# A change to a kernel

A Trainium2 kernel in Tile for eight cores. Each change is traced through the code before it is run; then its result is given, and at the end why.

## The inputs

From the reference program:

~~~python
kernel_name = 'mk_adaln_d1_jaxref_r8_7e6d00'
_drawn_inputs = setup_float32
def setup_float32(seed: int=0):
    np.random.seed(seed)
    _w = jnp.asarray
    def _L0_attn_setup():
        import jax, jax.numpy as jnp
        import numpy as np
        B, S, D = (8, 256, 128)
        EPS = 1e-07
        def _loc_weights(steps):
            idx = jnp.arange(steps)
            location = jnp.abs(idx[None, :] - idx[:, None]).astype(jnp.float32)
            lw = 1.0 / (location + EPS) * (location != 0).astype(jnp.float32)
            return lw
        key = jax.random.key(0)
        kx, kw = jax.random.split(key)
        x = jax.random.normal(kx, (B, S, D), dtype=jnp.float32)
        limit = float(np.sqrt(6.0 / (D + D)))
        W = jax.random.uniform(kw, (D, D), dtype=jnp.float32, minval=-limit, maxval=limit)
        b = jnp.zeros((D,), dtype=jnp.float32)
        return {'x': x, 'W': W, 'b': b}
    _L0_attn_in = _L0_attn_setup()
    def _L0_ffn_setup():
        import jax, jax.numpy as jnp
        import numpy as np
        D_MODEL, D_FF, N_EXPERTS, TOP_K = (128, 512, 8, 2)
        BATCH, SEQ = (2, 256)
        key = jax.random.key(0)
        ks = jax.random.split(key, 10)
        s = 0.02
        return {'x': jax.random.normal(ks[0], (BATCH, SEQ, D_MODEL), jnp.float32), 'Wg': jax.random.normal(ks[1], (D_MODEL, N_EXPERTS), jnp.float32) * s, 'W1': jax.random.normal(ks[2], (N_EXPERTS, D_MODEL, D_FF), jnp.float32) * s, 'b1': jnp.zeros((N_EXPERTS, D_FF), jnp.float32), 'W2': jax.random.normal(ks[3], (N_EXPERTS, D_FF, D_MODEL), jnp.float32) * s, 'b2': jnp.zeros((N_EXPERTS, D_MODEL), jnp.float32), 'Ws1': jax.random.normal(ks[4], (D_MODEL, D_FF), jnp.float32) * s, 'bs1': jnp.zeros((D_FF,), jnp.float32), 'Ws2': jax.random.normal(ks[5], (D_FF, D_MODEL), jnp.float32) * s, 'bs2': jnp.zeros((D_MODEL,), jnp.float32)}
    _L0_ffn_in = _L0_ffn_setup()
    _L0_c = _w((lambda *s: np.random.randn(*s).astype(np.float32) * 0.05)(8, 128))
    _L0_wmod = _w((lambda *s: np.random.randn(*s).astype(np.float32) * 0.05)(128, 6 * 128) * 128 ** (-0.5))
    _d = {'L0_attn_x': _L0_attn_in['x'], 'L0_attn_W': _L0_attn_in['W'], 'L0_attn_b': _L0_attn_in['b'], 'L0_ffn_Wg': _L0_ffn_in['Wg'], 'L0_ffn_W1': _L0_ffn_in['W1'], 'L0_ffn_b1': _L0_ffn_in['b1'], 'L0_ffn_W2': _L0_ffn_in['W2'], 'L0_ffn_b2': _L0_ffn_in['b2'], 'L0_ffn_Ws1': _L0_ffn_in['Ws1'], 'L0_ffn_bs1': _L0_ffn_in['bs1'], 'L0_ffn_Ws2': _L0_ffn_in['Ws2'], 'L0_ffn_bs2': _L0_ffn_in['bs2'], 'L0_c': _L0_c, 'L0_wmod': _L0_wmod}
    _x0 = _d['L0_attn_x']
    _d['L0_attn_x'] = jax.random.normal(jax.random.fold_in(jax.random.key(0), 1), (8, 1024, 128), dtype=_x0.dtype)
    del _x0
    return _d
def setup_float32(seed=0):
    import zlib
    import numpy as np
    out = dict(_drawn_inputs(seed))
    spreads = {'L0_attn_b': (0.0, 0.8),
     'L0_ffn_b1': (0.0, 0.8),
     'L0_ffn_b2': (0.0, 0.462),
     'L0_ffn_bs1': (0.0, 0.8),
     'L0_ffn_bs2': (0.0, 0.336)}
    factors = {'L0_attn_W': 8.0,
     'L0_ffn_Wg': 2.872,
     'L0_ffn_W1': 5.207,
     'L0_ffn_W2': 4.073,
     'L0_ffn_Ws1': 3.706,
     'L0_ffn_Ws2': 2.849}
    for name, (base, spread) in spreads.items():
        noise = np.random.default_rng([zlib.crc32(name.encode()), seed]).standard_normal(out[name].shape)
        drawn = base * np.exp(spread * noise) if base else spread * noise
        out[name] = jnp.asarray(drawn.astype(out[name].dtype))
    for name, factor in factors.items():
        out[name] = (out[name] * factor).astype(out[name].dtype)
    return out
def setup_inputs():
    return {k: jnp.asarray(v).astype(jnp.bfloat16) for k, v in setup_float32(0).items()}
~~~

## The kernel

This version passes the check below.

~~~python
from contextlib import ExitStack
import ml_dtypes
import numpy as np
import concourse.bass as bass
from concourse import mybir
from concourse.libnrt import (
    PhysicalAddress,
    get_dma_mask_from_physical,
    logical_to_physical_core_id,
)
F32 = mybir.dt.float32
BF = mybir.dt.bfloat16
I32 = mybir.dt.int32
ALU = mybir.AluOpType
AF = mybir.ActivationFunctionType
ET = mybir.EngineType
EIGHT = ("core_a", "core_b", "hbm")
def input_shard_spec():
    return {"L0_attn_x": (EIGHT, None, None), "L0_c": (EIGHT, None)}
def kernel(tc, ins, outs):
    nc = tc.nc
    out = outs[0]
    x, W, b = ins["L0_attn_x"], ins["L0_attn_W"], ins["L0_attn_b"]
    Wg, W1, b1 = ins["L0_ffn_Wg"], ins["L0_ffn_W1"], ins["L0_ffn_b1"]
    W2, b2 = ins["L0_ffn_W2"], ins["L0_ffn_b2"]
    Ws1, bs1 = ins["L0_ffn_Ws1"], ins["L0_ffn_bs1"]
    Ws2, bs2 = ins["L0_ffn_Ws2"], ins["L0_ffn_bs2"]
    c, wmod = ins["L0_c"], ins["L0_wmod"]
    P = 128
    J = 8
    E = 8
    NQ = 4
    V, G, A, T = nc.vector, nc.gpsimd, nc.scalar, nc.tensor
    with ExitStack() as st:
        cp = st.enter_context(tc.tile_pool(name="const", bufs=1))
        wk = st.enter_context(tc.tile_pool(name="work", bufs=2))
        dp = st.enter_context(tc.tile_pool(name="dram", bufs=2, space=bass.MemoryType.DRAM))
        ps = st.enter_context(tc.tile_pool(name="psum", bufs=2, space=bass.MemoryType.PSUM))
        A.preload_act_table(AF.Tanh)
        K = 2 * J - 1
        dist = np.abs(8 * (np.arange(P)[:, None, None] - np.arange(P)[None, None, :])
                      - (np.arange(K)[None, :, None] - 7)).astype(np.float32)
        table = np.zeros((P, K + 2, P), np.float32)
        table[:, 2:] = (np.float32(1) / (dist + np.float32(1e-7))) * (dist != 0)
        table[:, 0] = np.eye(P)
        table[:, 1] = -np.eye(P)
        cdram = nc.inline_tensor(table.astype(ml_dtypes.bfloat16), name="loc_table")
        cst = cp.tile([P, K + 2, P], BF, name="cst")
        ident, negI = cst[:, 0, :], cst[:, 1, :]
        xt = cp.tile([P, J, P], BF, name="xt")
        xv = x[0].rearrange("(p j) d -> p j d", j=J)
        ccol = cp.tile([P, 1], BF, name="ccol")
        wm = cp.tile([P, 768], BF, name="wm")
        Wsb = cp.tile([P, P], BF, name="Wsb")
        bcol = cp.tile([P, 1], BF, name="bcol")
        nc.sync.dma_start(out=xt[:, 0:4, :], in_=xv[:, 0:4, :])
        nc.scalar.dma_start(out=ccol[:], in_=c.rearrange("o d -> d o"), allow_slow_non_contiguous=True)
        nc.scalar.dma_start(out=wm[:], in_=wmod[:, :])
        nc.sync.dma_start(out=xt[:, 4:8, :], in_=xv[:, 4:8, :])
        nc.sync.dma_start(out=cst[:, 0:11, :], in_=cdram[:, 0:11, :])
        nc.scalar.dma_start(out=Wsb[:], in_=W[:, :])
        nc.scalar.dma_start(out=bcol[:], in_=b.rearrange("(d o) -> d o", o=1), allow_slow_non_contiguous=True)
        nc.sync.dma_start(out=cst[:, 11:, :], in_=cdram[:, 11:, :])
        W1r = cp.tile([P, E + 1, 512], BF, name="W1r")
        W2r = cp.tile([P, E + 1, 4, P], BF, name="W2r")
        Wgr = cp.tile([P, E], BF, name="Wgr")
        b1r = cp.tile([1, E + 1, 512], BF, name="b1r")
        b2r = cp.tile([E + 1, P], BF, name="b2r")
        nc.sync.dma_start(out=Wgr[:], in_=Wg[:, :])
        nc.sync.dma_start(out=W1r[:, 0, :], in_=Ws1[:, :])
        nc.sync.dma_start(out=b1r[:, 0:1, :], in_=bs1.rearrange("(a b f) -> a b f", a=1, b=1))
        nc.sync.dma_start(out=b1r[:, 1:, :], in_=b1.rearrange("(a e) f -> a e f", a=1))
        nc.sync.dma_start(out=W1r[:, 1:5, :], in_=W1[0:4].rearrange("e d f -> d e f"))
        nc.sync.dma_start(out=W1r[:, 5:9, :], in_=W1[4:8].rearrange("e d f -> d e f"))
        nc.sync.dma_start(out=W2r[:, 0, :, :], in_=Ws2.rearrange("(k f) d -> f k d", f=P))
        nc.sync.dma_start(out=b2r[0:E, :], in_=b2[:, :])
        nc.sync.dma_start(out=b2r[E:E + 1, :], in_=bs2.rearrange("(a f) -> a f", a=1))
        for e in range(0, E, 4):
            nc.sync.dma_start(out=W2r[:, 1 + e:5 + e, :, :].rearrange("f e k d -> f (e k) d"),
                              in_=W2[e:e + 4].rearrange("e (k f) d -> f (e k) d", f=P))
        with tc.manual_schedule(engines={ET.PE, ET.Activation, ET.DVE, ET.Pool}):
            ones = cp.tile([P, P], F32, name="ones")
            zer = cp.tile([P, P], F32, name="zer")
            V.memset(ones[:], 1.0)
            V.memset(zer[:], 0.0)
            mhalf = cp.tile([P, 4], F32, name="mhalf")
            V.memset(mhalf[:], -0.5)
            identf = cp.tile([P, P], F32, name="identf")
            G.affine_select(out=identf[:], in_=ones[:], pattern=[[-1, P]], compare_op=ALU.is_equal,
                            fill=0.0, base=0, channel_multiplier=1)
            M1 = cp.tile([P, P], F32, name="M1")
            G.affine_select(out=M1[:, 0:127], in_=zer[:, 0:127], pattern=[[0, 127]], compare_op=ALU.not_equal,
                            fill=-1.0, base=-127, channel_multiplier=1)
            G.memset(M1[:, 127:128], 0.0)
            G.tensor_tensor(out=M1[:, 0:127], in0=M1[:, 0:127], in1=identf[:, 0:127], op=ALU.add)
            e127 = cp.tile([1, P], BF, name="e127")
            V.memset(e127[:], 0.0)
            V.memset(e127[:, 127:128], 1.0)
            iota8 = cp.tile([P, E], F32, name="iota8")
            G.iota(out=iota8[:], pattern=[[1, E]], base=0, channel_multiplier=0,
                   allow_small_or_imprecise_dtypes=True)
            def ln_stats(src, n, tag):
                stt = wk.tile([P, n, 6], F32, name="stt", tag=f"stt{tag}")
                mv = wk.tile([P, n, 2], F32, name="mv", tag=f"mv{tag}")
                for i, s in enumerate(src):
                    V.bn_stats(out=stt[:, i, :], in_=s)
                for i in range(n):
                    V.bn_aggr(out=mv[:, i, :], in_=stt[:, i, :])
                rs = wk.tile([P, n], F32, name="rs", tag=f"rs{tag}")
                V.tensor_scalar(out=rs[:], in0=mv[:, :, 1], scalar1=1e-5, scalar2=None, op0=ALU.add)
                G.tensor_tensor(out=rs[:], in0=rs[:], in1=mhalf[:, 0:n], op=ALU.pow)
                return mv, rs
            n1 = cp.tile([P, J, P], BF, name="n1")
            vt = cp.tile([P, J, P + 1], BF, name="vt")
            V.memset(vt[:, :, P:P + 1], 1.0)
            hT = cp.tile([P, J * P], BF, name="hT")
            xT = cp.tile([P, J * P], BF, name="xT")
            xs = cp.tile([P, J, P], F32, name="xs")
            bc32 = cp.tile([P, 1], F32, name="bc32")
            tps, xps = {}, {}
            def normalize(js, mv, rs):
                for i, j in enumerate(js):
                    V.tensor_scalar(out=n1[:, j, :], in0=xt[:, j, :], scalar1=mv[:, i, 0:1], scalar2=rs[:, i:i + 1],
                                    op0=ALU.subtract, op1=ALU.mult)
            def flip(h):
                tp = ps.tile([P, 4, P], BF, name="tp", tag="hid", bufs=5)
                for i in range(4):
                    T.transpose(tp[:, i, :], n1[:, 4 * h + i, :], ident)
                A.activation(out=hT[:, 512 * h:512 * h + 512], in_=tp[:].rearrange("p a b -> p (a b)"),
                             func=AF.Identity, scale=ca_c, bias=sa_c)
            def project(lo, hi):
                xp = ps.tile([P, 512], F32, name="xp", tag="hid", bufs=5)
                T.matmul(xp[:, 0:hi - lo], lhsT=Wsb[:], rhs=hT[:, lo:hi], start=True, stop=True)
                A.activation(out=xT[:, lo:hi], in_=xp[:, 0:hi - lo], func=AF.Identity, bias=bc32[:, 0:1])
            th = cp.tile([P, 1], F32, name="th")
            A.activation(out=th[:], in_=ccol[:], func=AF.Tanh, scale=0.5)
            mva, rsa = ln_stats([xt[:, j, :] for j in range(4)], 4, "a")
            sg = cp.tile([P, 1], F32, name="sg")
            V.tensor_scalar(out=sg[:], in0=th[:], scalar1=0.5, scalar2=0.5, op0=ALU.mult, op1=ALU.add)
            sl = cp.tile([P, 1], F32, name="sl")
            V.tensor_tensor(out=sl[:], in0=sg[:], in1=ccol[:], op=ALU.mult)
            hiB = cp.tile([P, P], BF, name="hiB")
            loB = cp.tile([P, P], BF, name="loB")
            V.tensor_scalar(out=hiB[:], in0=ones[:], scalar1=sl[:, 0:1], scalar2=None, op0=ALU.mult)
            lo = cp.tile([P, 1], F32, name="lo")
            V.tensor_tensor(out=lo[:], in0=sl[:], in1=hiB[:, 0:1], op=ALU.subtract)
            V.tensor_scalar(out=loB[:], in0=ones[:], scalar1=lo[:, 0:1], scalar2=None, op0=ALU.mult)
            mcp = ps.tile([P, 8], F32, name="mcp", tag="hid", bufs=5)
            cols = [0, 1, 3, 4]
            for n, j in enumerate(cols):
                T.matmul(mcp[:, n:n + 1], lhsT=wm[:, j * P:(j + 1) * P], rhs=hiB[:, 0:1], start=(n == 0), stop=False,
                         skip_group_check=True)
            for n, j in enumerate(cols):
                T.matmul(mcp[:, n:n + 1], lhsT=wm[:, j * P:(j + 1) * P], rhs=loB[:, 0:1], start=False, stop=(n == 3),
                         skip_group_check=True)
            mbp = ps.tile([P, 512], F32, name="mbp", tag="hid", bufs=5)
            for n, w in enumerate((hiB, loB)):
                T.matmul(mbp[:, 0:384], lhsT=w[:], rhs=wm[:, 0:384], start=(n == 0), stop=False, skip_group_check=True)
                T.matmul(mbp[:, 384:512], lhsT=w[:], rhs=wm[:, 640:768], start=False, stop=(n == 1),
                         skip_group_check=True)
            mB = cp.tile([P, 512], F32, name="mB")
            A.copy(out=mB[:], in_=mbp[:])
            mag = cp.tile([P, 256], F32, name="mag")
            A.activation(out=mag[:], in_=mbp[:, 256:512], func=AF.Abs)
            mvb, rsb = ln_stats([xt[:, j, :] for j in range(4, 8)], 4, "a")
            normalize(range(4), mva, rsa)
            mc = cp.tile([P, 4], F32, name="mc")
            V.tensor_copy(out=mc[:], in_=mcp[:, 0:4])
            V.tensor_scalar(out=mc[:, 1:4:2], in0=mc[:, 1:4:2], scalar1=1.0, scalar2=None, op0=ALU.add)
            sa_c, ca_c, sb_c, cb_c = (mc[:, i:i + 1] for i in range(4))
            V.tensor_copy(out=bc32[:], in_=bcol[:])
            AT32 = cp.tile([P, P], F32, name="AT32")
            AT = cp.tile([P, P], BF, name="AT")
            G.tensor_scalar(out=AT32[:], in0=M1[:], scalar1=cb_c, scalar2=None, op0=ALU.mult)
            G.tensor_copy(out=AT32[:, 127:128], in_=sb_c)
            G.tensor_copy(out=AT[:], in_=AT32[:])
            flip(0)
            project(0, 256)
            normalize(range(4, 8), mvb, rsb)
            flip(1)
            g2 = mB[:, 256:512]
            sgn = cp.tile([P, 256], F32, name="sgn")
            V.tensor_scalar(out=sgn[:], in0=g2, scalar1=0.0, scalar2=2.0, op0=ALU.is_ge, op1=ALU.mult)
            V.tensor_scalar(out=mag[:], in0=mag[:], scalar1=0.25, scalar2=None, op0=ALU.max)
            V.scalar_tensor_tensor(out=g2, in0=sgn[:], scalar=-1.0, in1=mag[:], op0=ALU.add, op1=ALU.mult)
            gaB, gbB = mB[:, 256:384], mB[:, 384:512]
            gvB = cp.tile([P, P], BF, name="gvB")
            V.scalar_tensor_tensor(out=gvB[:], in0=mB[:, 128:256], scalar=1.0, in1=gaB, op0=ALU.add, op1=ALU.mult)
            for h in range(2):
                sl4 = slice(4 * h, 4 * h + 4)
                V.tensor_tensor(out=vt[:, sl4, 0:P], in0=n1[:, sl4, :],
                                in1=gvB[:].unsqueeze(1).to_broadcast([P, 4, P]), op=ALU.mult)
            saB = cp.tile([P, P], F32, name="saB")
            G.tensor_tensor(out=saB[:], in0=mB[:, 0:128], in1=gaB, op=ALU.mult)
            G.tensor_tensor(out=xs[:, 0:4], in0=xt[:, 0:4], in1=saB[:].unsqueeze(1).to_broadcast([P, 4, P]), op=ALU.add)
            gb16 = cp.tile([P, P], BF, name="gb16")
            G.tensor_copy(out=gb16[:], in_=gbB)
            every = cp.tile([P, NQ, 8, 2 * P], BF, name="every")
            mine = cp.tile([P, J, P], BF, name="mine")
            x2 = cp.tile([P, J, P], F32, name="x2")
            W1p = cp.tile([P, E + 1, 512], BF, name="W1p")
            W2p = cp.tile([P, E + 1, 4, P], BF, name="W2p")
            b2p = cp.tile([E + 1, P], BF, name="b2p")
            Wgf = cp.tile([P, E], F32, name="Wgf")
            sel = cp.tile([E, E, P], BF, name="sel")
            def gate_weights():
                Wg32 = cp.tile([P, E], F32, name="Wg32")
                V.tensor_copy(out=Wg32[:], in_=Wgr[:])
                gwp = ps.tile([P, E], F32, name="gwp", tag="hid", bufs=5)
                T.matmul(gwp[:], lhsT=AT32[:], rhs=Wg32[:], start=True, stop=True)
                V.tensor_copy(out=Wgf[:], in_=gwp[:])
            def up_weights(e, copy):
                wp = ps.tile([P, 512], F32, name="wp", tag="hid", bufs=5)
                T.matmul(wp[:], lhsT=AT[:], rhs=W1r[:, e, :], start=True, stop=False)
                T.matmul(wp[:], lhsT=e127[:], rhs=b1r[:, e, :], start=False, stop=True)
                copy(out=W1p[:, e, :], in_=wp[:])
            def down_weights(e):
                G.tensor_tensor(out=W2p[:, e], in0=W2r[:, e], in1=gb16[:].unsqueeze(1).to_broadcast([P, 4, P]),
                                op=ALU.mult)
            n2s, cms = [], []
            for i in range(2):
                n2 = cp.tile([P, 2, P], F32, name=f"n2_{i}")
                G.memset(n2[:, :, P - 1:P], 1.0)
                n2s.append(n2)
                cm = cp.tile([P, 2, E + 2], BF, name=f"cm_{i}")
                G.memset(cm[:], 1.0)
                cms.append(cm)
            PTs, avs, hAs, cTs, cBs = {}, {}, {}, {}, {}
            sps, zs = {}, {}
            def a_s(q, p):
                if p == 0:
                    PTs[q] = wk.tile([P, J, 2 * P], BF, name="PT", tag="PT")
                sp = ps.tile([P, 2, 2 * P], F32, name="sp", tag="hid", bufs=5)
                for i in range(2):
                    jt = 2 * p + 1 - i
                    T.matmul(sp[:, i, :], lhsT=hT[:, jt * P:(jt + 1) * P], rhs=xT[:, 256 * q:256 * q + 256],
                             start=True, stop=True, skip_group_check=True)
                sps[q, p] = sp
            def a_z(q, p):
                z = wk.tile([P, 2, 2 * P], F32, name="z", tag="z", bufs=3)
                k0 = 2 * q - 2 * p + 6
                base = cst[:, k0 + 2:k0 + 3, :]
                lw = bass.AP(base.tensor, base.offset, [base.ap[0], (P, 2), (1, 2 * P)])
                V.tensor_tensor(out=z[:], in0=sps[q, p][:], in1=lw, op=ALU.mult)
                zs[q, p] = z
            def a_t(q, p):
                A.activation(out=zs[q, p][:], in_=zs[q, p][:], func=AF.Tanh)
            def a_e(q, p):
                A.activation(out=PTs[q][:, 2 * p:2 * p + 2, :], in_=zs[q, p][:], func=AF.Exp)
            def a_v(q, p):
                if p == 0:
                    avs[q] = ps.tile([P, 2, P + 1], F32, name="av", tag="av", bufs=1)
                    for i in range(2):
                        T.matmul(avs[q][:, i, :], lhsT=negI, rhs=vt[:, 2 * q + i, :], start=(i == 0), stop=False,
                                 skip_group_check=True)
                for s in (2 * p, 2 * p + 1):
                    jt = s ^ 1
                    for i in range(2):
                        T.matmul(avs[q][:, i, :], lhsT=PTs[q][:, s, i * P:(i + 1) * P], rhs=vt[:, jt, :], start=False,
                                 stop=(s == J - 1 and i == 1), skip_group_check=True)
            def a_x(q):
                av = avs[q]
                rec = wk.tile([P, 2], F32, name="rec", tag="rec")
                V.tensor_scalar(out=rec[:], in0=av[:, :, P], scalar1=1e-7, scalar2=None, op0=ALU.add)
                V.reciprocal(out=rec[:], in_=rec[:])
                for i in range(2):
                    js = 2 * q + i
                    V.scalar_tensor_tensor(out=x2[:, js, :], in0=av[:, i, 0:P], scalar=rec[:, i:i + 1],
                                           in1=xs[:, js, :], op0=ALU.mult, op1=ALU.add)
            def gate(q):
                js = (2 * q, 2 * q + 1)
                mv, rs = ln_stats([x2[:, j, :] for j in js], 2, "b")
                yield
                n2, cm = n2s[q % 2], cms[q % 2]
                for i, j in enumerate(js):
                    V.tensor_scalar(out=n2[:, i, 0:P - 1], in0=x2[:, j, 0:P - 1], scalar1=mv[:, i, 0:1],
                                    scalar2=rs[:, i:i + 1], op0=ALU.subtract, op1=ALU.mult)
                yield
                tp = ps.tile([P, 2, P], F32, name="tpf", tag="av", bufs=1)
                for i in range(2):
                    T.transpose(tp[:, i, :], n2[:, i, :], identf[:])
                yield
                nT = wk.tile([P, 2, P], F32, name="nT", tag="nT")
                A.copy(out=nT[:], in_=tp[:])
                hA = wk.tile([P, 2 * P], BF, name="hA", tag="hA", bufs=3)
                V.tensor_copy(out=hA[:], in_=tp[:].rearrange("p a b -> p (a b)"))
                hAs[q] = hA
                yield
                gp = ps.tile([P, 2, E], F32, name="gp", tag="av", bufs=1)
                for i in range(2):
                    T.matmul(gp[:, i, :], lhsT=nT[:, i, :], rhs=Wgf[:], start=True, stop=True, skip_group_check=True)
                yield
                lg = wk.tile([P, 2, E], F32, name="lg", tag="lg")
                V.tensor_copy(out=lg[:], in_=gp[:])
                mx = wk.tile([P, 2, 8], F32, name="mx", tag="mx")
                ix = wk.tile([P, 2, 8], mybir.dt.uint32, name="ix", tag="ix")
                for i in range(2):
                    V.max(out=mx[:, i, :], in_=lg[:, i, :])
                dv = wk.tile([P, 2], F32, name="dv", tag="dv")
                V.tensor_tensor(out=dv[:], in0=mx[:, :, 0], in1=mx[:, :, 1], op=ALU.subtract)
                for i in range(2):
                    V.max_index(out=ix[:, i, :], in_max=mx[:, i, :], in_values=lg[:, i, :])
                yield
                A.activation(out=dv[:], in_=dv[:], func=AF.Tanh, scale=0.5)
                c1 = wk.tile([P, 2, E], F32, name="c1", tag="c1")
                c2 = wk.tile([P, 2, E], F32, name="c2", tag="c2")
                for k, dst in enumerate((c1, c2)):
                    V.tensor_tensor(out=dst[:], in0=iota8[:].unsqueeze(1).to_broadcast([P, 2, E]),
                                    in1=ix[:, :, k:k + 1].to_broadcast([P, 2, E]), op=ALU.is_equal)
                yield
                w = wk.tile([P, 2, 2], F32, name="w", tag="w")
                for k, sign in enumerate((0.5, -0.5)):
                    V.tensor_scalar(out=w[:, :, k], in0=dv[:], scalar1=sign, scalar2=0.5, op0=ALU.mult, op1=ALU.add)
                for k, dst in enumerate((c1, c2)):
                    V.tensor_tensor(out=dst[:], in0=dst[:], in1=w[:, :, k:k + 1].to_broadcast([P, 2, E]), op=ALU.mult)
                V.tensor_tensor(out=cm[:, :, 0:E], in0=c1[:], in1=c2[:], op=ALU.add)
                yield
                ctp = ps.tile([E + 1, 2, P], BF, name="ctp", tag="av", bufs=1)
                for i in range(2):
                    T.transpose(ctp[:, i, :], cm[:, i, 0:E + 1], ident)
                yield
                cT = wk.tile([E + 1, 2, P], BF, name="cT", tag="cT", bufs=3)
                V.tensor_copy(out=cT[:], in_=ctp[:])
                cTs[q] = cT
                cBs[q] = None
                if q > 0:
                    cd = dp.tile([E, 2 * P], BF, name="cd", tag="cd")
                    cB = wk.tile([P, E, 2 * P], BF, name="cB", tag="cB")
                    nc.sync.dma_start(out=cd[:], in_=cT[0:E].rearrange("e a b -> e (a b)"))
                    nc.sync.dma_start(out=cB[:].rearrange("p e t -> p (e t)"),
                                      in_=cd[:].rearrange("(o e) t -> o (e t)", o=1).to_broadcast([P, E * 2 * P]))
                    cBs[q] = cB
                yield
            ORDER = (0, 3, 1, 2, 6, 4, 5, 8, 7)
            DE = ((3, 6), (3, 6, 8), (3, 6, 8), (3, 6, 8))
            UNITS = []
            for q in range(NQ):
                dv = [(e, h) for e in ORDER if e in DE[q] for h in range(2)]
                ac = [(e, h) for e in ORDER if e not in DE[q] for h in range(2)]
                us, n = [], len(dv)
                for k in range(len(ac)):
                    us.append(ac[k])
                    if (k + 1) * n // len(ac) > k * n // len(ac):
                        us.append(dv.pop(0))
                UNITS.append(us)
            NU = 2 * (E + 1)
            LAG = 3
            hcs, hds, ys = {}, {}, {}
            def make_hc(q, e0, m):
                hc2 = wk.tile([P, 2, 2 * P], BF, name="hc2", tag="hc2", bufs=4)
                if cBs[q] is not None:
                    src = cBs[q][:, e0 - 1:e0 - 1 + m, :]
                else:
                    cb = ps.tile([P, 2, 2 * P], F32, name="cb", tag="hid", bufs=5)
                    for i in range(m):
                        T.matmul(cb[:, i, :], lhsT=sel[:, e0 - 1 + i, :], rhs=cTs[q][0:E].rearrange("e a b -> e (a b)"),
                                 start=True, stop=True, skip_group_check=True)
                    src = cb[:, 0:m, :]
                V.tensor_tensor(out=hc2[:, 0:m, :], in0=hAs[q][:].unsqueeze(1).to_broadcast([P, m, 2 * P]),
                                in1=src, op=ALU.mult)
                for i in range(m):
                    hcs[q, e0 + i] = hc2[:, i, :]
            def mm1(q, u):
                e, h = UNITS[q][u]
                dve = e in DE[q]
                late = dve and cBs[q] is not None
                hc = hAs[q][:] if e == 0 or late else hcs[q, e]
                hp = ps.tile([P, 2, 2 * P], F32, name="hp", tag="hid", bufs=5)
                for i in range(2):
                    f = 2 * h + i
                    T.matmul(hp[:, i, :], lhsT=W1p[:, e, f * P:(f + 1) * P], rhs=hc, start=True, stop=True,
                             skip_group_check=True)
                hd = wk.tile([P, 2, 2 * P], BF, name="hd", tag="hd", bufs=6)
                if not dve:
                    A.activation(out=hd[:], in_=hp[:], func=AF.Relu)
                elif not late:
                    V.tensor_scalar(out=hd[:], in0=hp[:], scalar1=0.0, scalar2=None, op0=ALU.max)
                else:
                    V.scalar_tensor_tensor(out=hd[:], in0=hp[:], scalar=0.0,
                                           in1=cBs[q][:, e - 1:e, :].to_broadcast([P, 2, 2 * P]),
                                           op0=ALU.max, op1=ALU.mult)
                hds[q, u] = hd
            def mm2(q, u):
                e, h = UNITS[q][u]
                if u == 0:
                    ys[q] = ps.tile([P, 2, P], F32, name="y", tag="y", bufs=2)
                y, hd = ys[q], hds[q, u]
                for f in range(2):
                    for i in range(2):
                        T.matmul(y[:, i, :], lhsT=hd[:, f, i * P:(i + 1) * P], rhs=W2p[:, e, 2 * h + f, :],
                                 start=(u == 0 and f == 0 and i == 0), stop=False, skip_group_check=True)
                if u == NU - 1:
                    for i in range(2):
                        T.matmul(y[:, i, :], lhsT=cTs[q][:, i, :], rhs=b2p[:], start=False, stop=(i == 1),
                                 skip_group_check=True)
                    V.tensor_tensor(out=mine[:, 2 * q:2 * q + 2, :], in0=y[:], in1=x2[:, 2 * q:2 * q + 2, :], op=ALU.add)
            ov = out.rearrange("r (p j) d -> p r j d", j=J)
            def phys(node, r):
                return logical_to_physical_core_id(r, node, trn_type="TRN2")
            def send(cc, q):
                for arm in tc.SwitchCoreId([ET.Pool, ET.SP], n=256):
                    r = arm.logical % 8
                    node = arm.node_id_4
                    first = arm.logical - r
                    root = phys(node, first)
                    if r == 0:
                        inc = sum(bin(get_dma_mask_from_physical(phys(node, first + s), root)).count("1")
                                  for s in range(1, 8))
                        nc.sync.dma_start(out=ov[:, 0, 2 * q:2 * q + 2, :], in_=mine[:, 2 * q:2 * q + 2, :])
                        if q == 0:
                            cc.wait_entry_barrier(synchronizes=[every[:]])
                        cc.wait_inc(cc.sems[q], inc, acquire=[every[:, q]])
                        nc.sync.dma_start(out=ov[:, 1:8, 2 * q:2 * q + 2, :].rearrange("p r j d -> p r (j d)"),
                                          in_=every[:, q, 1:8, :])
                    else:
                        pa = PhysicalAddress.from_phys(root, node_id=node)
                        cc.remote_dma(every[:, q, r, :], mine[:, 2 * q:2 * q + 2, :].rearrange("p a b -> p (a b)"),
                                      remote_sem=cc.sems[q], pid=pa.pnc, routing_id=pa.rid,
                                      dma_engine_mask=get_dma_mask_from_physical(arm.pa.phys, root))
            with tc.collective(replica_groups=[list(range(8))], shared_outs=[every[:]], sems=NQ) as cc:
                plan = {0: ["g", "s0"], 1: ["z0"], 2: ["g", "t0"], 3: ["g", "e0", "s1"], 4: ["g", "z1"], 5: ["g", "t1"],
                        6: ["g", "e1"], 7: ["g", "s2"], 8: ["z2"], 9: ["g", "t2"], 10: ["g", "e2", "s3"], 11: ["g", "z3"],
                        12: ["t3", "v0"], 13: ["e3", "v1"], 14: ["v2"], 16: ["v3"], 17: ["x"]}
                pieces = {"s": a_s, "z": a_z, "t": a_t, "e": a_e, "v": a_v}
                def go(q, bg, words):
                    for w in words.split() if isinstance(words, str) else words:
                        if w == "g":
                            next(bg, None)
                        elif q < NQ:
                            if w == "x":
                                a_x(q)
                            else:
                                pieces[w[0]](q, int(w[1]))
                V_ = V.tensor_copy
                go(0, None, "s0 z0 t0 s1 z1 e0")
                project(256, 512)
                go(0, None, "t1 s2 e1 z2 t2 s3 e2 z3 t3")
                up_weights(0, V_)
                go(0, None, "e3 v0 v1")
                project(512, 1024)
                go(0, None, "v2 v3")
                gate_weights()
                G.tensor_copy(out=sel[:], in_=identf[0:E, 0:E].unsqueeze(2).to_broadcast([E, E, P]))
                up_weights(3, V_)
                down_weights(0)
                G.tensor_tensor(out=b2p[:], in0=b2r[:], in1=gb16[0:E + 1, :], op=ALU.mult)
                down_weights(3)
                g0 = gate(0)
                go(0, g0, "x g")
                go(1, g0, "s0 z0 t0 s1 e0")
                up_weights(1, V_)
                go(1, g0, "g z1 t1 g g e1 s2")
                up_weights(2, V_)
                go(1, g0, "g z2 t2 s3 g")
                G.tensor_tensor(out=xs[:, 4:8], in0=xt[:, 4:8], in1=saB[:].unsqueeze(1).to_broadcast([P, 4, P]),
                                op=ALU.add)
                for e in ORDER[2:]:
                    down_weights(e)
                mm1(0, 0)
                mm1(0, 1)
                go(1, g0, "e2 z3 g")
                up_weights(6, V_)
                up_weights(4, A.copy)
                go(1, g0, "t3 g")
                up_weights(5, A.copy)
                go(1, g0, "e3 g")
                up_weights(8, A.copy)
                up_weights(7, V_)
                for _ in g0:
                    pass
                go(1, None, "v0 v1 v2 v3 x")
                for g in range(2, NQ * NU + LAG):
                    q, u = divmod(g, NU)
                    if u == 0 and q + 1 < NQ or g == 2:
                        bg = gate(q + 1)
                    if q < NQ:
                        go(q + 2, bg if q + 1 < NQ else iter(()), plan.get(u, ()) if g > 2 else plan[0] + plan[1] + plan[2])
                        if q == 0:
                            for e0 in {2: (3, 1), 5: (5,), 9: (7,)}.get(u, ()):
                                make_hc(0, e0, 2)
                        else:
                            for e0, m in {2: ((1, 2),), 7: ((4, 2),), 13: ((7, 1),)}.get(u, ()):
                                make_hc(q, e0, m)
                        mm1(q, u)
                    if g >= LAG:
                        mm2(*divmod(g - LAG, NU))
                        if (g - LAG) % NU == NU - 1:
                            send(cc, (g - LAG) // NU)
~~~

## The check

Each version is built for the chip and then run in the instruction-level simulator with its race detector on. The run must end, and the outputs must be finite and agree with the reference within bounds. A version can fail by a data race, a semaphore race, a deadlock, NaN or inf, wrong values, a read of memory that it has not written, or a refusal by the build. The simulator fills memory that was never written with NaN and refuses most reads of bytes that still belong to an earlier tile. Tile gives a tile its slot at its first write; tiles of one tag take their slots in the order in which the code first writes them, while other ready work may be reordered; a deadlock over slots is found when the kernel is built. The race detector takes semaphore waits and drains, with what follows from them, as order. Queue order serves between TensorE's matmuls and transposes, except in the row-tile case below; on another engine it does not order a compute instruction's write after an earlier compute instruction's read, whatever the distance. It also counts as data races, when nothing orders them, two engines on one PSUM bank and 32-partition quadrant, reads included; two matmuls from different row tiles of one tiling mode into one bank and quadrant; and two Pool instructions in which different Q7 cores both read or both write the same 16 partitions, the cores being counted from each operand's start partition. A wait on an engine's compute instruction covers its earlier compute instructions. Most reads of SBUF or PSUM bytes last written under another tensor's name are refused, padding included.

## Change 1, to the kernel above

~~~diff
--- before.py
+++ after.py
@@ -459,7 +459,7 @@
                 mm1(0, 0)
                 mm1(0, 1)
                 go(1, g0, "e2 z3 g")
-                up_weights(6, V_)
+                up_weights(6, G.tensor_copy)
                 up_weights(4, A.copy)
                 go(1, g0, "t3 g")
                 up_weights(5, A.copy)
~~~

### Trace

1. The diff has one hunk with one line. `up_weights(6, V_)` becomes `up_weights(6, G.tensor_copy)`. `V_` is `V.tensor_copy`. The call's `copy` argument is used once, in `copy(out=W1p[:, e, :], in_=wp[:])`. Touched: the source tile `wp` (tag "hid", bufs=5, pool `ps`), the destination `W1p[:, 6, :]` in SBUF, and the engine that drains the tile. Shapes, tags and indices stay the same.

2. Where does the source live? `wp = ps.tile([P, 512], F32, name="wp", tag="hid", bufs=5)`, and `ps` is opened with `space=bass.MemoryType.PSUM`. 512 fp32 is 2048 bytes, one full PSUM bank on 128 partitions. It is written by `T.matmul(wp[:], lhsT=AT[:], rhs=W1r[:, e, :], start=True, stop=False)` and then by the bias matmul with `e127`, `stop=True`. TensorE can write PSUM only, so the tile is certainly in PSUM when the copy reads it.

3. Which engine now reads it? `V, G, A, T = nc.vector, nc.gpsimd, nc.scalar, nc.tensor`, so `G.tensor_copy` is the GpSimd copy, bound to that engine explicitly; it is not `nc.any`, which could be routed elsewhere. The Trainium skill's page on PSUM states that GpSimd can neither read nor write PSUM, and that a GpSimd operation with a PSUM operand fails the compiler back end's verifier with "GPSIMD Instructions cannot access PSUM". The operand `in_=wp[:]` is such an operand.

4. Does any existing Pool instruction in the kernel already take a PSUM operand, which would contradict that reading? The Pool compute calls are: `G.affine_select` on `ones` and `zer` (pool `cp`), `G.memset` on M1, n2 and cm (SBUF), `G.tensor_tensor` on `M1`, `rs`, `saB`, `xs`, `W2p`, `b2p`, all from SBUF pools, `G.iota`, `G.tensor_scalar` on `M1` with `cb_c`, and `G.tensor_copy` of `sb_c`, `AT32`, `gbB`, `identf`. `cb_c` and `sb_c` are slices of `mc`, a `cp` tile that `V.tensor_copy(out=mc[:], in_=mcp[:, 0:4])` filled from PSUM first. `gbB` is a slice of `mB`, an SBUF tile filled by `A.copy(out=mB[:], in_=mbp[:])`. So every PSUM tile is drained by V or A before Pool sees it; the changed line would be the only Pool access to PSUM.

5. Is the line reached? It sits in straight-line Python inside the collective block, after `go(1, g0, "e2 z3 g")`, outside any loop or condition and outside `SwitchCoreId`. It runs once while the kernel is being traced, on every core. `up_weights` calls `copy` unconditionally, with e = 6. The instruction is therefore always emitted.

6. Would anything else go wrong first? Consider the slot order of "hid": the tiles first written around it are `hp` of `mm1(0, 1)`, then `wp` for 6, then `wp` for 4. That sequence is unchanged; only the reader that releases the slot differs. Pool has just been given `G.tensor_tensor(out=xs[:, 4:8], ...)` and seven `down_weights` calls for `ORDER[2:]` = 1, 2, 6, 4, 5, 8, 7, so under the manual schedule the copy would stand behind them on Pool's queue. Does one of those wait on something behind the copy? They read `W2r`, `gb16`, `xt` and `saB`, which come from loads and earlier instructions, so no cycle appears. A late release would cost time only.

7. Could `W1p[:, 6, :]` be read too soon? Its reader is `mm1` with e = 6, whose first unit is after `up_weights(6, ...)` in code; Tile derives the dependency from the tile access whichever engine writes. Destination dtype and shape are legal: BF, [128, 512], SBUF, matching the source's 512 columns. The destination raises nothing; only the source does.

8. Weighing: the single changed operand is a PSUM read by GpSimd, which has no path to that memory, emitted on every schedule. The slot-order and dependency questions closed. The rule is one of operand legality, tested on the instruction itself, so it is expected to be met before any simulation of values or races. The forecast is a refusal at the build, with the GpSimd copy out of `wp` as the named instruction.

Verdict before the run: the build refuses it (chance of passing: 2 in 100).

### Result

The version was refused by the build.

~~~text
ValueError: I-452 (InstTensorCopy): ins[0], tensor 'wp_449', is in PSUM, which the Pool engine (nc.gpsimd) cannot read or write, and the compiler refuses it. Issue this instruction on nc.vector or nc.scalar, or give it a tensor in SBUF
~~~

## Trying a fix

Step 3 found this: ins[0] of I-452, 'wp_449', is the PSUM tile handed to `G.tensor_copy` by `up_weights(6, G.tensor_copy)`. The repair must drain it on an engine that reaches PSUM while still relieving Vector; `A.copy` does both, as the next call shows.

~~~diff
--- before.py
+++ after.py
@@ -460,5 +460,5 @@
                 mm1(0, 1)
                 go(1, g0, "e2 z3 g")
-                up_weights(6, G.tensor_copy)
+                up_weights(6, A.copy)
                 up_weights(4, A.copy)
                 go(1, g0, "t3 g")
~~~

ScalarE reads PSUM and already performs this copy for experts 4, 5, 7's neighbour 8 with the same shapes. No tile, slot count or write order changes. The new risk is a cycle through the Activation queue, but the copy stands behind `e2` and directly before the copy for expert 4, and needs only two earlier TensorE matmuls. Rounding to BF stays the same kind of cast. A pass is strongly expected. Chance of passing: 96 in 100.

The patched version passed the check.

The run confirms that the refusal is gone and that the version passes the simulator's check; it was not run on a chip. The patch cures the fault without adding order. It gives up the use of Pool, while the copy stays off Vector. The forecast's "needs only two earlier TensorE matmuls" holds for the operand alone: on its queue the copy also follows the gate's `Tanh`, which waits for Vector's `dv`.

## Why change 1 failed

The deciding rule is operand legality: GpSimd has neither a read nor a write path to PSUM, as the message and the Trainium skill's page on PSUM both state. No wait or slot order can mend such an operand. Before the change `up_weights(6, V_)` kept the read on Vector, which may read PSUM. The other calls of `up_weights` pass `V_` or `A.copy`, so the same slip stands nowhere else.

The trace in hindsight. Steps 2 and 3 decided it, and both hold. Recounted: 512 fp32 values are 2048 bytes, one bank; `ORDER[2:]` holds seven experts; `mm1(0, 1)` runs unit `(0, 1)`, so expert 6 is first used after its weights are written. Step 4's list of Pool compute calls holds no other PSUM operand. The result settles that the refusal comes at the build. The questions of steps 6 and 7 were not run for the failing version, since no program was made; the patched version's pass concerns a copy on the Activation queue and does not answer them for Pool.

To carry over. When a change moves an instruction to GpSimd, here through a function argument, follow each operand, inputs and output alike, to its tile and check which memory space the tile's pool names. GpSimd may take no operand in PSUM; a copy that reads or writes PSUM belongs on Vector or Scalar.
